# A change to a kernel

A Trainium2 kernel in raw Bass. Each change is traced through the code before it is run; then its result is given, and at the end why.

## The inputs

The reference program's inputs, by name, type and shape:

~~~text
x: float32 [4, 512, 512]
ctx_1024: float32 [4, 512, 256]
L0_xattn_Wq: float32 [128, 256]
L0_xattn_bq: float32 [128]
L0_xattn_Wk: float32 [128, 256]
L0_xattn_bk: float32 [128]
L0_ffn_ln1_w: float32 [512]
L0_ffn_ln2_w: float32 [512]
L0_ffn_wq: float32 [512, 2048]
L0_ffn_wk: float32 [512, 2048]
L0_ffn_wv: float32 [512, 2048]
L0_ffn_wo: float32 [2048, 512]
L0_ffn_gate_w: float32 [16, 512]
L0_ffn_eg_w: float32 [16, 352, 512]
L0_ffn_eu_w: float32 [16, 352, 512]
L0_ffn_ed_w: float32 [16, 512, 352]
L0_ffn_sg_w: float32 [704, 512]
L0_ffn_su_w: float32 [704, 512]
L0_ffn_sd_w: float32 [512, 704]
~~~

## The kernel

This version passes the check below. Parts that the changes do not touch are left out, as marked.

~~~python
import math
from contextlib import ExitStack
import concourse.bass as bass
from concourse import mybir
F32 = mybir.dt.float32
F32R = mybir.dt.float32r
BF16 = mybir.dt.bfloat16
I32 = mybir.dt.int32
U32 = mybir.dt.uint32
ALU = mybir.AluOpType
ACT = mybir.ActivationFunctionType
AX = mybir.AxisListType
P = 128
NB = 4
S = 512
D = 512
DC = D // P
# ... lines 18 to 20 left out
T = NB * S
# ... lines 22 to 25 left out
E = 16
TOPK = 6
I = 352
NSH = 2
NE = E + NSH
IT = [(0, 128), (128, 128), (256, 96)]
SHARED = [3 * P, 2 * P]
REST = NSH * I - sum(SHARED)
assert 2 * REST == P
UNITS = (T * TOPK + E * (P - 1)) // P
GU, DN = 2 * DC * I, len(IT) * D
EW = GU + DN
SGU = [2 * DC * SHARED[0], 2 * DC * SHARED[1] + DC * P]
SAT = [0, SGU[0] + DN]
WARM = EW + SGU[0]
assert SAT[1] + SGU[1] + DN == NSH * EW and WARM + 2 * SGU[1] <= EW + 3 * GU
SLOTS = 3
EARLY_UNITS = 4
CH = 512
HP_CHUNKS = 20
# ... lines 46 to 51 left out
ONE, EARLY = 1, 1
# ... lines 53 to 64 left out
def counting(sem):
    counters = []
# ... lines 67 to 70 left out
def placing(nc, slab):
    place = [slab]
    def at(name, shape, dt=F32):
# ... lines 74 to 92 left out
def cross_attention(nc, sem, following, ps, ident, neg_half, eps, HS, hT, slab, x, ctxT, wqkT, bqk, ln1, spill,
                    row_buf, next_w, ld_next, next_wqk, next_wv, feat_at, qkT, corner):
    with ExitStack() as ctx:
        sb = lambda name, shape, dt=F32: ctx.enter_context(nc.sbuf_tensor(name, shape, dt))
        at = placing(nc, slab)
        space = [at(f"space1_{s}", [P, (ST + 1) * S], F32R) for s in ("hi", "lo")]
        prob = at("prob1", [P, ST, S])
        xT = [at(f"xT_{s}", [P, ST, S], F32R) for s in ("hi", "lo")]
# ... lines 101 to 120 left out
        ld_w, ld_b, ld_x, ld_f = sem("ld_w"), sem("ld_b"), [sem(f"ld_x{u}") for u in range(2)], [sem(f"ld_f{u}") for u in range(2)]
# ... lines 122 to 126 left out
        dve_st1, dve_mv1, pool_x1, pool_c = sem("dve_st1"), sem("dve_mv1"), sem("pool_x1"), sem("pool_c1")
# ... lines 128 to 131 left out
        pool_s1, act_hs, pool_h, dve_h = sem("pool_s1"), sem("act_hs"), sem("pool_h1"), sem("dve_h1")
# ... lines 133 to 158 left out
        def _(sp):
# ... lines 160 to 171 left out
            for n in range(NB):
                u = n % 2
                spill_rows(n)
                if n + 2 < NB:
                    sp.wait_ge(spilled[u], 16)
                    for i in range(ST):
                        sp.wait_ge(act_hs, ST * n + i + 1)
                        sp.dma_start(X[u][:, i, :], x[n + 2][:, i, :]).then_inc(ld_x[u], 16)
# ... lines 180 to 186 left out
        def _(pool):
            done = [0]
            def step(out, a, b, op):
                done[0] += 1
                nc.gpsimd.tensor_tensor(out, a, b, op).then_inc(pool_c, 1)
                pool.wait_ge(pool_c, done[0])
            def deviation(k, ready):
# ... lines 194 to 197 left out
                nc.gpsimd.tensor_tensor(shift[:, k, :], shift[:, k, :], rstd[:, k, :], ALU.mult).then_inc(ready, 1)
# ... lines 199 to 210 left out
            def low_feat(n):
                pool.wait_ge(act_f, n + 1)
                nc.gpsimd.tensor_tensor(feat_s[1], feat[n % 2], feat_s[0].bitcast(F32), ALU.subtract).then_inc(pool_f, 1)
            def normed(n):
# ... lines 215 to 217 left out
                for i in range(ST):
# ... lines 219 to 221 left out
                    nc.gpsimd.tensor_tensor(h_row(n, i), h_row(n, i), ln1b[:], ALU.mult).then_inc(pool_h, 1)
# ... lines 223 to 238 left out
            nc.gpsimd.tensor_tensor(next_wv[1], next_raw[1], next_wv[0].bitcast(F32), ALU.subtract).then_inc(pool_v, 1)
# ... lines 240 to 242 left out
        def _(pe):
# ... lines 244 to 291 left out
            def normed_rows(n):
# ... lines 293 to 296 left out
                for i in range(ST):
                    if n < NB - 2:
                        pe.wait_ge(pool_h, ST * n + i + 1)
                    else:
                        pe.wait_ge(dve_h, ST * (n - NB + 2) + i + 1)
# ... lines 302 to 357 left out
        def _(act):
            def high_of_tiles(hi, kind, n):
                for i in range(ST):
                    act.wait_ge(pe_t, tile(kind, n) + i + 1)
                    nc.scalar.copy(hi(i), bank(kind, n, i)[:].rearrange("p (j t) -> p j t", j=ST)).then_inc(act_t, 1)
            def high_feat(n):
# ... lines 364 to 366 left out
                nc.scalar.copy(feat_s[0], feat[n % 2]).then_inc(act_f, 1)
# ... lines 368 to 395 left out
            rows = lambda n: lambda i: hT[0][:, :, (ST * n + i) * P:(ST * n + i + 1) * P]
# ... lines 397 to 400 left out
            nc.scalar.copy(w_s[0][:], w_raw[:]).then_inc(act_w, 1)
# ... lines 402 to 427 left out
            nc.scalar.copy(next_wqk[0], next_raw[0]).then_inc(act_nw, 1)
            act.wait_ge(ld_next[1], 16)
            act.wait_ge(pool_f, LAST)
            nc.scalar.copy(next_wv[0], next_raw[1]).then_inc(act_v, 1)
# ... lines 432 to 437 left out
        def _(dve):
            def statistics(n):
                dve.wait_ge(ld_x[n % 2], 16 if n < 2 else 16 * (1 + ST))
# ... lines 441 to 445 left out
            def low_of_tiles(lo, hi, kind, n):
                for i in range(ST):
                    dve.wait_ge(act_t, tile(kind, n) + i + 1)
                    nc.vector.tensor_tensor(lo(i), bank(kind, n, i)[:].rearrange("p (j t) -> p j t", j=ST),
                                            hi(i).bitcast(F32), ALU.subtract).then_inc(dve_t, 1)
            def normed(n):
                dve.wait_ge(pool_x1, n + 1)
                for i in range(ST):
# ... lines 454 to 456 left out
                    nc.vector.scalar_tensor_tensor(out=h_row(n, i), in0=HS[:, row], scalar=rms[:, n % 2, i:i + 1],
                                                   in1=ln1b[:], op0=ALU.mult, op1=ALU.mult).then_inc(dve_h, 1)
            def low_qk1(n):
                for m in range(2):
                    dve.wait_ge(act_qk, 2 * n + m + 1)
                    nc.vector.scalar_tensor_tensor(out=qkT[1][:, m, :], in0=ps_qk[m][:], scalar=bias[:, m:m + 1],
                                                   in1=qkT[0][:, m, :].bitcast(F32), op0=ALU.add,
                                                   op1=ALU.subtract).then_inc(dve_qk, 1)
# ... lines 465 to 467 left out
            def add_mixed(n, between=None):
                for i in range(ST):
                    dve.wait_ge(pe_m, ST * n + i + 1)
                    nc.vector.tensor_tensor(X[n % 2][:, i, :], bank("m", n, i)[:], X[n % 2][:, i, :], ALU.add).then_inc(dve_x1, 1)
# ... lines 472 to 480 left out
            rows = lambda part, n: lambda i: hT[part][:, :, (ST * n + i) * P:(ST * n + i + 1) * P]
# ... lines 482 to 486 left out
            nc.vector.tensor_tensor(w_s[1][:], w_raw[:], w_s[0][:].bitcast(F32), ALU.subtract).then_inc(dve_w, 1)
            dve.wait_ge(act_f, 1)
            nc.vector.tensor_tensor(feat_s[1], feat[0], feat_s[0].bitcast(F32), ALU.subtract).then_inc(dve_f, 1)
# ... lines 490 to 492 left out
            for n in range(NB):
# ... lines 494 to 499 left out
                if n == 0:
                    low_of_tiles(*both(xT), "x", 0)
# ... lines 502 to 506 left out
                if n:
                    low_of_tiles(*both(xT), "x", n)
                if n + 1 < NB:
                    low_qk1(n + 1)
                low_of_tiles(*both(aT), "a", n)
            normed(NB - 2)
            dve.wait_ge(act_nw, 1)
            nc.vector.tensor_tensor(next_wqk[1], next_raw[0], next_wqk[0].bitcast(F32), ALU.subtract).then_inc(dve_nw, 1)
            add_mixed(LAST)
            low_of_tiles(*row_parts(NB - 2), "h", NB - 2)
            next_qk(0)
            normed(LAST)
            next_qk(1)
            low_of_tiles(*row_parts(LAST), "h", LAST)
def attention_counters(sem):
    counters, count = counting(sem)
    for name in ("pool_hi", "pool_lo", "pe_qk", "act_qk", "dve_qk", "pe_v", "act_v", "dve_v", "pe_s", "dve_mask", "dve_max", "act_exp",
                 "pe_t", "act_t", "dve_t", "pe_o", "act_o", "dve_o", "dve_ri", "pe_w", "dve_acc", "chunk_high", "chunk_low"):
        count(name)
    return counters
# ... lines 527 to 533 stand in the diff
                   whole, split_w):
    STEPS = 2 * NB
    VG = TT // 2
    with ExitStack() as ctx:
        sb = lambda name, shape, dt=F32: ctx.enter_context(nc.sbuf_tensor(name, shape, dt))
        at = placing(nc, slab)
        pT = [at(f"pT_{s}", [P, ST, S], F32R) for s in ("hi", "lo")]
        oT = [at(f"oT_{s}", [P, S], F32R) for s in ("hi", "lo")]
        chunk_raw = [at(f"chunk_raw{k}", [P, CH]) for k in range(2)]
        chunk_hi = [at(f"chunk_hi{k}", [P, CH], F32R) for k in range(2)]
        v_hi = at("v_hi", [P, NB * (ST - 1), 2 * HD], F32R)
        prob = [at(f"prob_{i}", [P, (i + 1) * P]) for i in range(ST)]
        v_s = [v_hi, sb("v_lo", [P, NB * (ST - 1), 2 * HD], F32R)]
        v_last = sb("v_last", [P, NB, 2 * HD])
        p_last = sb("p_last", [P, P])
        wqk_s = [[w.rearrange("p (m c n) -> p m c n", m=2, c=DC) for w in pair] for pair in (wqk_0, wv_or_qk)]
        wv_s = [w.rearrange("p (c n) -> p c n", c=DC) for w in wv_or_qk]
        wo_s = [sb(f"wo_{s}", [P, 2, D], F32R) for s in ("hi", "lo")]
        negmax = sb("negmax", [P, 2, ST])
        rsum = sb("rsum", [P, 2, ST])
        rinv = sb("rinv", [P, 2, ST])
        zero = sb("zero", [P, 1])
        ps_t, ps_p, ps_w = ps[2:4], ps[4:6], ps[6:8] + ps[2:4]
        ps_s = [ps_p[1], ps_p[0], ps[1], ps[0]]
# ... lines 558 to 563 left out
        pool_0 = sem("pool_0")
        (pool_hi, pool_lo, pe_qk, act_qk, dve_qk, pe_v, act_v, dve_v, pe_s, dve_mask, dve_max, act_exp,
         pe_t, act_t, dve_t, pe_o, act_o, dve_o, dve_ri, pe_w, dve_acc, chunk_high, chunk_low) = counters
# ... lines 567 to 576 left out
        def _(sp):
# ... lines 578 to 581 left out
            def store_chunk(g, c, more=True):
                k, turn = c % 2, HP_CHUNKS // 2 * g + c // 2
# ... lines 584 to 587 left out
                sp.wait_ge(chunk_stored[k], 32 * turn + 32)
# ... lines 589 to 606 left out
        def _(pool):
            def split(r, dst, done):
                nc.gpsimd.tensor_tensor(dst[0], raw[r], zero[:].to_broadcast([P, 1024]), ALU.add).then_inc(pool_hi, 1)
                pool.wait_ge(pool_hi, ONE + done + 1)
                nc.gpsimd.tensor_tensor(dst[1], raw[r], dst[0].bitcast(F32), ALU.subtract).then_inc(pool_lo, 1)
            def split_chunk(g, c):
                k, turn = c % 2, HP_CHUNKS // 2 * g + c // 2
                pool.wait_ge(ld_chunk[k], 16 * turn + 16)
                nc.gpsimd.tensor_tensor(chunk_hi[k][:], chunk_raw[k][:], zero[:].to_broadcast([P, CH]), ALU.add).then_inc(chunk_high, 1)
                pool.wait_ge(chunk_high, ONE + HP_CHUNKS * g + c + 1)
                nc.gpsimd.tensor_tensor(chunk_raw[k][:].bitcast(F32R), chunk_raw[k][:], chunk_hi[k][:].bitcast(F32),
                                        ALU.subtract).then_inc(chunk_low, 1)
            nc.gpsimd.memset(zero[:], 0.0).then_inc(pool_0, 1)
            pool.wait_ge(pool_0, 1)
            for buf in oT + wo_s:
                nc.gpsimd.memset(buf[:].bitcast(F32), 0.0).then_inc(pool_0, 1)
            for buf in pT:
                nc.gpsimd.memset(buf[:].bitcast(F32), 0.0).then_inc(pool_0, 1)
            nc.gpsimd.memset(rinv[:], 0.0).then_inc(pool_0, 1)
# ... lines 626 to 645 left out
        def _(pe):
# ... lines 647 to 655 left out
            def pair(g, last=False):
# ... lines 657 to 668 left out
                for s in range(STEPS):
# ... lines 670 to 672 left out
                    more = s + 1 < STEPS or not last
# ... lines 674 to 683 left out
                    if s == 0:
                        pe.wait_ge(pool_0, 8)
# ... lines 686 to 729 left out
        def _(act):
# ... lines 731 to 733 left out
            def pair(g, last=False):
                for v in range(VG):
# ... lines 736 to 738 left out
                    nc.scalar.copy(v_s[0][:, v_split(v), :], ps_p[v % 2][:, v_width(v)].rearrange("p (k n) -> p k n", n=2 * HD)).then_inc(act_v, 1)
                for s in range(STEPS):
                    n = STEPS * g + s
                    if s == 0:
                        act.wait_ge(pool_0, 8)
# ... lines 744 to 748 left out
                    more = s + 1 < STEPS or not last
# ... lines 750 to 761 left out
                    nc.scalar.copy(oT[0][:], ps_o[:]).then_inc(act_o, 1)
# ... lines 763 to 766 left out
        def _(dve):
# ... lines 768 to 775 left out
            def add_output(s, n):
                dve.wait_ge(dve_ri, ONE + n)
                dve.wait_ge(dve_acc, ONE + ST * n)
                for i in range(ST):
# ... lines 780 to 782 left out
                    nc.vector.scalar_tensor_tensor(out=hs, in0=ps_w[i][:], scalar=rinv[:, (s - 1) % 2, i:i + 1],
                                                   in1=hs, op0=ALU.mult, op1=ALU.add).then_inc(dve_acc, 1)
            def pair(g, last=False):
                for v in range(VG):
                    dve.wait_ge(act_v, ONE + VG * g + v + 1)
                    nc.vector.tensor_tensor(v_s[1][:, v_split(v), :], ps_p[v % 2][:, v_width(v)].rearrange("p (k n) -> p k n", n=2 * HD),
                                            v_s[0][:, v_split(v), :].bitcast(F32), ALU.subtract).then_inc(dve_v, 1)
                for s in range(STEPS):
                    n = STEPS * g + s
                    more = s + 1 < STEPS or not last
                    if s == 0:
                        dve.wait_ge(pool_0, 8)
                    for k, i in enumerate(TILES):
                        dve.wait_ge(pe_s, ONE + ST * n + k + 1)
                        diagonal = ps_s[i][:, i * P:(i + 1) * P]
                        nc.vector.tensor_tensor(diagonal, diagonal, causal[:], ALU.add).then_inc(dve_mask, 1)
# ... lines 799 to 804 left out
                    for k, i in enumerate(TILES):
# ... lines 806 to 808 left out
                        nc.vector.tensor_tensor(pT[1][:, 0:split, w], ps_t[k % 2][:, 0:split * P].rearrange("p (j t) -> p j t", t=P),
                                                pT[0][:, 0:split, w].bitcast(F32), ALU.subtract).then_inc(dve_t, 1)
# ... lines 811 to 815 left out
                    nc.vector.tensor_tensor(oT[1][:], ps_o[:], oT[0][:].bitcast(F32), ALU.subtract).then_inc(dve_o, 1)
# ... lines 817 to 820 left out
def normed_again(nc, sem, ps, ident, neg_half, eps, HS, hT, logits, rows, pad_rows, ln2, gateT, spill, warm, split_w):
    NG = TT // ST
    with ExitStack() as ctx:
        sb = lambda name, shape, dt=F32: ctx.enter_context(nc.sbuf_tensor(name, shape, dt))
# ... lines 825 to 840 left out
        act_sq, pool_c, pool_r = sem("act_sq3"), sem("pool_c3"), sem("pool_r3")
        dve_h, pe_t, act_t, dve_t = sem("dve_h3"), sem("pe_t3"), sem("act_t3"), sem("dve_t3")
# ... lines 843 to 846 left out
        def _(sp):
# ... lines 848 to 852 left out
            for half in range(2):
                sp.dma_start(warm[:, half * EW:half * EW + SGU[0]].bitcast(F32), split_w[half][:, 0:SGU[0]]).then_inc(ld_w, 16)
            for pad in pad_rows:
                sp.dma_start(pad, zeros[:]).then_inc(padded, 16)
            for g in range(NG):
                sp.wait_ge(dve_h, ST * (g + 1))
                sp.dma_start(rows[g], norm[g % 2][:]).then_inc(stored[g % 2], 16)
# ... lines 860 to 867 left out
        def _(pool):
            done = [0]
            def step(out, a, b, op):
                done[0] += 1
                nc.gpsimd.tensor_tensor(out, a, b, op).then_inc(pool_c, 1)
                pool.wait_ge(pool_c, done[0])
# ... lines 874 to 974 left out
def shared_expert(nc, sem, following, ps, ident, HS, hT, logits, token_of, weight_of, expert_of, base_of, ends_of,
                  slab, warm, ring, split_w, out, stored, first_rows, rows, ld_rows, ld_ring, added, begin):
    NBLK = T // S
    STEPS = NSH * NBLK
    NI = len(IT)
    with ExitStack() as ctx:
        sb = lambda name, shape, dt=F32: ctx.enter_context(nc.sbuf_tensor(name, shape, dt))
        at = placing(nc, slab + 4 * WARM)
        gate_up = lambda w, k: w[:, 0:2 * DC * SHARED[k]].rearrange("p (m c i) -> p m c i", m=2, c=DC)
# ... lines 984 to 991 left out
        free = [w[:].rearrange("p h n -> p (h n)") for w in first_rows]
# ... lines 993 to 997 left out
        before = sb("before", [P, P], BF16)
# ... lines 999 to 1020 left out
        ps_g, ps_u, ps_d, ps_r, ps_c = ps[0:2], ps[2:4], ps[4:6], ps[6], ps[7]
# ... lines 1022 to 1028 left out
        ld_dn, ld_gu, pool_0 = sem("ld_dn4"), sem("ld_gu4"), sem("pool_04")
        pe_g, pe_u, act_s, dve_p, act_h, dve_h = (sem(k) for k in ("pe_g", "pe_u", "act_s", "dve_p", "act_h4", "dve_h4"))
        pe_d, dve_acc = sem("pe_d"), sem("dve_acc4")
# ... lines 1032 to 1038 left out
        def _(sp):
            def load_down(k):
                for half in range(2):
                    sp.dma_start(wdn_s[half][:].rearrange("p c n -> p (c n)").bitcast(F32),
                                 split_w[half][:, SAT[k] + SGU[k]:SAT[k] + SGU[k] + DN]).then_inc(ld_dn, 16)
            def load_ring(half, columns):
                first = NSH * EW
                sp.dma_start(ring[:, half * EW + columns.start:half * EW + columns.stop].bitcast(F32),
                             split_w[half][:, first + columns.start:first + columns.stop]).then_inc(ld_ring, 16)
            load_down(0)
            for half in range(2):
                sp.dma_start(wgu_1[half][:].bitcast(F32), split_w[half][:, SAT[1]:SAT[1] + SGU[1]]).then_inc(ld_gu, 16)
            sp.wait_ge(pe_u, NI * NBLK)
            load_ring(0, slice(0, EW))
            load_ring(1, slice(0, GU))
            sp.wait_ge(pe_d, ST * NBLK)
# ... lines 1055 to 1058 left out
            sp.wait_ge(pe_u, NI * STEPS)
# ... lines 1060 to 1065 left out
        def _(pool):
            nc.gpsimd.memset(ones[:], 1.0).then_inc(pool_0, 1)
            nc.gpsimd.iota(count[:], pattern=[[1, P]], base=0, channel_multiplier=0,
                           allow_small_or_imprecise_dtypes=True).then_inc(pool_0, 1)
            nc.gpsimd.iota(token[:], pattern=[[P, TT]], base=1, channel_multiplier=1,
                           allow_small_or_imprecise_dtypes=True).then_inc(pool_0, 1)
            nc.gpsimd.iota(spare[:], pattern=[[0, 1]], base=T + 1, channel_multiplier=1,
                           allow_small_or_imprecise_dtypes=True).then_inc(pool_0, 1)
            nc.gpsimd.memset(step_of[:], float(2 * EW)).then_inc(pool_0, 1)
            pool.wait_ge(pool_0, 5)
            nc.gpsimd.memset(step_of[:].rearrange("p (a b) -> p a b", b=3)[:, :, 2:3], -float(4 * EW)).then_inc(pool_0, 1)
            nc.gpsimd.affine_select(out=before[:], in_=ones[:], compare_op=ALU.is_gt, fill=0.0, base=0,
                                    pattern=[[1, P]], channel_multiplier=-1).then_inc(pool_0, 1)
# ... lines 1079 to 1087 left out
            for k in range(begin.shape[-1]):
                nc.gpsimd.dma_start(begin[:, k:k + 1], ident[:, 0:1]).then_inc(added, 16)
            pool.wait_ge(dve_tt, 1)
            for u in range(EARLY_UNITS):
                nc.gpsimd.indirect_dma_start(first_rows[u % 2][:, u // 2, :], None, rows,
                                             bass.IndirectOffsetOnAxis(ap=token_of[:, u:u + 1], axis=0),
                                             bounds_check=T + P - 1, oob_is_err=True).then_inc(ld_rows[u % 2], 16)
        @block.tensor
        def _(pe):
# ... lines 1097 to 1107 left out
            def down(n):
                if n % NBLK == 0:
                    pe.wait_ge(ld_dn, 32 * (n // NBLK + 1))
                pe.wait_ge(dve_h, NI * (n + 1))
                for i in range(ST):
                    if ST * n + i >= 2:
                        pe.wait_ge(dve_acc, ST * n + i - 1)
                    for c in range(NI):
                        h_hi, h_lo = [h[:, c, i * P:(i + 1) * P] for h in hh[n % 2]]
                        w_hi, w_lo = [x[:, c, :] for x in wdn_s]
                        if rest(n, c):
                            nc.tensor.matmul(ps_d[i % 2][:], h_hi, w_hi, start=False, stop=False)
                            last = nc.tensor.matmul(ps_d[i % 2][:], h_hi[0:REST], w_lo[0:REST], start=False, stop=True)
                        else:
                            last = matmul3(nc, ps_d[i % 2][:], (h_hi, h_lo), (w_hi, w_lo), c == 0, c == NI - 1)
                    last.then_inc(pe_d, 1)
                    into_table(n + 1, NI + i)
            for n in range(STEPS):
# ... lines 1126 to 1128 left out
                for c in range(NI):
                    q = NI * n + c
                    if q >= 2:
                        pe.wait_ge(dve_p, q - 1)
                    if rest(n, c):
# ... lines 1134 to 1140 left out
                        last.then_inc(pe_u, 1)
# ... lines 1142 to 1144 left out
                    for m, bank in enumerate((ps_g[q % 2], ps_u[q % 2])):
# ... lines 1146 to 1148 left out
                        last.then_inc((pe_g, pe_u)[m], 1)
# ... lines 1150 to 1157 left out
                if n == 1:
                    pe.wait_ge(dve_r, PICKED)
                    pe.wait_ge(pool_0, 7)
# ... lines 1161 to 1165 left out
        def _(act):
# ... lines 1167 to 1181 left out
            for n in range(STEPS):
                for c in range(NI):
                    q = NI * n + c
                    if rest(n, c):
                        act.wait_ge(pe_u, q + 1)
                    else:
                        act.wait_ge(pe_g, q + 1 - max(0, n - NBLK))
                    if q:
                        act.wait_ge(dve_p, q)
                    if rest(n, c):
                        nc.scalar.activation(silu[0:REST, :], ps_u[q % 2][REST:P, :], ACT.Silu).then_inc(act_s, 1)
                    else:
                        nc.scalar.activation(silu[:], ps_g[q % 2][:], ACT.Silu).then_inc(act_s, 1)
                    act.wait_ge(dve_p, q + 1)
                    w = REST if rest(n, c) else P
                    nc.scalar.copy(hh[n % 2][0][0:w, c, :], prod[0:w, :]).then_inc(act_h, 1)
# ... lines 1198 to 1202 left out
        def _(dve):
            done = [0]
            def step(ins):
                done[0] += 1
                ins.then_inc(dve_c, 1)
                dve.wait_ge(dve_c, done[0])
            def running(a, b, src, axis, size):
                at = lambda x, lo, hi: x[:, lo:hi, :] if axis == 1 else x[:, :, lo:hi]
# ... lines 1211 to 1217 left out
            def logits_less_maximum():
                step(nc.vector.tensor_reduce(mx[:], logits[:], AX.X, ALU.max))
                nc.vector.tensor_tensor(tmp[:], logits[:], wide(mx[:]), ALU.subtract).then_inc(dve_r, 1)
# ... lines 1221 to 1251 left out
            def place_blocks(ends):
# ... lines 1253 to 1256 left out
                nc.vector.tensor_reduce(unit[:, 1:2], over[:], AX.X, ALU.add).then_inc(dve_unit, 1)
# ... lines 1258 to 1270 left out
            def split_slots():
# ... lines 1272 to 1279 left out
                nc.vector.tensor_tensor(values[:, :, :, 2], share, share_hi.bitcast(F32), ALU.subtract).then_inc(dve_r, 1)
# ... lines 1281 to 1284 left out
            def columns(n, slot, some=range(RING)):
# ... lines 1286 to 1292 left out
                for b in some:
                    r, t = divmod(RING * k + b, TT)
                    nc.vector.scalar_tensor_tensor(out=in_column[b][:], in0=count[:].unsqueeze(1).to_broadcast([P, 3, P]),
                                                   scalar=column[:, t, r:r + 1],
                                                   in1=values[:, t, r, :].unsqueeze(2).to_broadcast([P, 3, P]),
                                                   op0=ALU.is_equal, op1=ALU.mult).then_inc(dve_column, 1)
            ahead = lambda n, c: 1 if at_slot.get((n, c), 0) else 0
            dve.wait_ge(pool_0, 7)
            logits_less_maximum()
            for n in range(STEPS):
                for c in range(NI):
                    w = REST if rest(n, c) else P
                    q = NI * n + c
                    dve.wait_ge(act_s, q + 1)
                    dve.wait_ge(pe_u, q + 1)
                    if q:
                        dve.wait_ge(dve_h, q)
                    nc.vector.tensor_tensor(prod[0:w, :], ps_u[q % 2][0:w, :], silu[0:w, :], ALU.mult).then_inc(dve_p, 1)
                    columns(n, c, range(ahead(n, c)))
                    dve.wait_ge(act_h, q + 1)
                    low = hh[n % 2][0][REST:P, c, :] if rest(n, c) else hh[n % 2][1][:, c, :]
                    nc.vector.tensor_tensor(low, prod[0:w, :], hh[n % 2][0][0:w, c, :].bitcast(F32), ALU.subtract).then_inc(dve_h, 1)
# ... lines 1315 to 1339 left out
            empty = tmp[:].rearrange("p t e -> p (t e)")[:, 0:UNITS]
            step(nc.vector.tensor_scalar(empty, ps_table[:, 0:UNITS], 0.0, None, ALU.is_equal))
            step(nc.vector.tensor_scalar(empty, empty, spare[:], None, ALU.mult))
            nc.vector.scalar_tensor_tensor(out=token_of[:], in0=empty, scalar=-1.0, in1=ps_table[:, 0:UNITS],
                                           op0=ALU.add, op1=ALU.add).then_inc(dve_tt, 1)
            step(nc.vector.tensor_copy(weight_of[:], ps_table[:, P:P + UNITS]))
            nc.vector.tensor_tensor(weight_of[:], ps_table[:, 2 * P:2 * P + UNITS], weight_of[:], ALU.add).then_inc(dve_tt, 1)
            dve.wait_ge(dve_acc, ST * (STEPS - 1))
            for i in range(ST):
                add_down(nc, dve, STEPS - 1, i, HS, ps_d, pe_d, dve_acc, NBLK)
def add_down(nc, dve, n, i, HS, ps_d, pe_d, dve_acc, NBLK):
    t = n % NBLK * ST + i
    dve.wait_ge(pe_d, ST * n + i + 1)
    hs = HS[:, t * D:(t + 1) * D]
    nc.vector.tensor_tensor(hs, ps_d[i % 2][:], hs, ALU.add).then_inc(dve_acc, 1)
def routed_experts(nc, sem, counters, ps, ident, token_of, weight_of, expert_of, base_of, ends_of, rows, ring, xg, ld_x, ld_ring,
                   added, begin, stored, split_w, out):
    NI = len(IT)
    PIECES = 8
    PIECE = EW // PIECES
    LOADED, PER_EXPERT = 48, 16 * 2 * PIECES
    assert EW % PIECES == 0
    TURNS = (UNITS - 5) // 2
    assert UNITS == 2 * TURNS + 5
    FIRST = 16 * begin.shape[-1]
    STORED = 16 * (NB - 1 + ST)
    with ExitStack() as ctx:
        sb = lambda name, shape, dt=F32: ctx.enter_context(nc.sbuf_tensor(name, shape, dt))
        sb("ring_rest", [P, SLOTS * 2 * EW - EW - 3 * GU], F32R)
        xT = [[sb(f"xT5_{q}{s}", [P, DC, P], F32R) for s in ("hi", "lo")] for q in range(2)]
        hT = [sb(f"hT5_{s}", [P, NI, P], F32R) for s in ("hi", "lo")]
# ... lines 1371 to 1382 stand in the diff
            sp.wait_ge(stored, STORED)
            for e in range(1, E):
                if e >= SLOTS:
                    done = sp.value_load(ends_of[0:1, e - SLOTS:e - SLOTS + 1], min_val=0, max_val=UNITS)
                    sp.wait_ge(pe_d, ONE + done)
                sp.wait_ge(ld_ring, LOADED + PER_EXPERT * (e - 1))
                for half in range(2):
                    for k in range(PIECES):
                        at, source = (e % SLOTS * 2 + half) * EW + k * PIECE, (NSH + e) * EW + k * PIECE
                        sp.dma_start(ring[:, at:at + PIECE].bitcast(F32), split_w[half][:, source:source + PIECE]).then_inc(ld_ring, 16)
            sp.wait_ge(ld_ring, LOADED + PER_EXPERT * (E - 1))
# ... lines 1394 to 1401 stand in the diff
                                             compute_op=ALU.add).then_inc(added, 16)
# ... lines 1403 to 1412 stand in the diff
                    pool.wait_ge(dve_y, ONE + m - 2)
                    pool.wait_ge(added, FIRST + 16 * (m - 3))
                if gathers:
                    take_waits(2 * m - 3)
                if scatters:
# ... lines 1418 to 1453 stand in the diff
                pe.wait_ge(ld_ring, PER_EXPERT * expert + LOADED)
                pe.wait_ge(dve_x, ONE + n + 1)
                for m, (bank, done) in enumerate(((ps_g, pe_g), (ps_u, pe_u))):
                    for j in range(DC):
                        last = matmul3(nc, bank[:, 0:I], [x[:, j, :] for x in xT[q]], weights(at, (m * DC + j) * I, I),
                                       j == 0, j == DC - 1)
                    last.then_inc(done, 1)
            def products(n):
                pe.wait_ge(dve_p, ONE + n + 1)
# ... lines 1463 to 1524 stand in the diff
                if before:
                    weigh(n - 1, 1 - q)
# ... lines 1527 to 1546 stand in the diff
        sb = lambda name, shape, dt=F32: ctx.enter_context(nc.sbuf_tensor(name, shape, dt))
        sem = lambda name: ctx.enter_context(nc.semaphore(name))
        spill = nc.dram_tensor("x1_spill", [NB, P, ST, D], F32, kind="Internal").ap()
        rows = nc.dram_tensor("normed_rows", [T + P, D], F32, kind="Internal").ap()
        tiled = lambda a: a[0:T, :].rearrange("(b t p) n -> b p t n", p=P, b=NB)
        pads = lambda a: [a[T + k * P:T + (k + 1) * P, :] for k in range(1)]
        ident = sb("ident", [P, P])
        causal = sb("causal", [P, P])
        neg_half = sb("neg_half", [P, ST])
        eps = sb("eps", [P, 2, ST])
        ps = [ctx.enter_context(nc.psum_tensor(f"ps{k}", [P, 512], F32)) for k in range(8)]
        constants(nc, sem, ident, causal, neg_half, eps)
        split_w = nc.dram_tensor("split_weights", [2, P, CHUNKS * CH], F32, kind="Internal").ap()
        token_of = sb("token_of", [P, UNITS], U32)
        weight_of = sb("weight_of", [P, UNITS])
        expert_of = sb("expert_of", [1, UNITS], I32)
        base_of = sb("base_of", [1, UNITS], I32)
        ends_of = sb("ends_of", [1, E], I32)
        xg = [sb(f"xg{q}", [P, 2, D]) for q in range(2)]
        begin = sb("begin", [P, 3])
        ld_xg, ld_ring, added, stored = [sem(f"ld_xg{q}") for q in range(2)], sem("ld_ring"), sem("added"), sem("stored")
        reserved = sb("slab", [P, EW + 3 * GU], F32R)
# ... lines 1569 to 1571 left out
        with ExitStack() as stream:
            HS = stream.enter_context(nc.sbuf_tensor("HS", [P, TT * D], F32))
            hT = [stream.enter_context(nc.sbuf_tensor(f"hT_{s}", [P, DC, T], F32R)) for s in ("hi", "lo")]
            with ExitStack() as early:
# ... lines 1576 to 1579 left out
                corner = nc.alloc_sbuf_tensor_at("corner", [P, 2, P], F32, offset=slab + 4 * (EW + 3 * GU - 2 * P))
                raw = [w[:].rearrange("p h n -> p (h n)") for w in xg]
                ld_raw = [sem(f"ld_raw{r}") for r in range(2)]
                of_attention = attention_counters(sem)
                cross_attention(nc, sem, of_attention, ps, ident, neg_half, eps, HS, hT, slab, x, ctxT, wqkT, bqk, ln1, spill,
                                xg, (wqk[0], wv[0]), ld_raw, wqk_0, wv_or_qk, feat_at, qkT, corner)
                self_attention(nc, sem, of_attention, ps, ident, causal, HS, hT, slab, raw, ld_raw, wqk_0, wv_or_qk, qkT, corner, wqk, wv, wo,
                               whole, split_w)
            logits = stream.enter_context(nc.sbuf_tensor("logits", [P, TT, E], F32))
            normed_again(nc, sem, ps, ident, neg_half, eps, HS, hT, logits, tiled(rows), pads(rows) + pads(out), ln2, gateT, spill,
                         warm, split_w)
            of_routed = routed_counters(sem)
            shared_expert(nc, sem, of_routed, ps, ident, HS, hT, logits, token_of, weight_of, expert_of, base_of, ends_of,
                          slab, warm, ring, split_w, tiled(out), stored, xg, rows, ld_xg, ld_ring, added, begin)
        routed_experts(nc, sem, of_routed, ps, ident, token_of, weight_of, expert_of, base_of, ends_of, rows, ring, xg, ld_xg, ld_ring,
                       added, begin, stored, split_w, out)
def kernel(**inputs):
    import numpy as np
    import concourse.bacc as bacc
    from concourse.bass_utils import run_bass_kernel_spmd
    a = {k: np.asarray(v) for k, v in inputs.items()}
    w = lambda name: a["L0_ffn_" + name]
    chunks = lambda m: m.reshape(-1, P, m.shape[-1]).transpose(1, 0, 2)
    experts_of = lambda e, s: np.concatenate([w(e), w(s).reshape(NSH, I, D)])
    down = np.concatenate([w("ed_w").transpose(0, 2, 1), w("sd_w").T.reshape(NSH, I, D)])
# ... lines 1605 to 1611 stand in the diff
    half = lambda lo, hi: [m[:, :, lo:hi].reshape(P, -1) for m in (sg, su)]
    rows_of = lambda lo, hi: chunks(sd[lo:hi]).reshape(P, -1)
    ends = slice(NSH * I - REST, NSH * I)
    shared = np.concatenate([*half(0, SHARED[0]), rows_of(0, SHARED[0]), *half(SHARED[0], sum(SHARED)),
                             np.concatenate([su[:, :, ends], sg[:, :, ends]], axis=2).reshape(P, -1),
                             rows_of(SHARED[0], sum(SHARED)), np.concatenate([sd[ends], sd[ends]])], axis=1)
    whole = np.concatenate([shared, whole[:, 0:E].reshape(P, E * EW)], axis=1)
    whole = np.concatenate([whole, np.zeros((P, (CHUNKS + 2) * CH - NE * EW), np.float32)], axis=1)
    cycled = lambda m: np.concatenate([m, m[0:1]])
    arrays = {
        "x": a["x"].reshape(NB, ST, P, D).transpose(0, 2, 1, 3),
        "ctxT": a["ctx_1024"].transpose(0, 2, 1).reshape(NB, CC, P, S).transpose(0, 2, 1, 3),
        "wqkT": np.stack([chunks(a["L0_xattn_Wq"].T), chunks(a["L0_xattn_Wk"].T)], axis=1),
        "bqk": np.stack([a["L0_xattn_bq"], a["L0_xattn_bk"]], axis=1),
        "ln1": w("ln1_w"),
        "ln2": w("ln2_w"),
        "wqk": cycled(qk.transpose(3, 2, 0, 1, 4).reshape(H, P, 2 * DC * HD)),
        "wv": cycled(w("wv").reshape(DC, P, HP, 2 * HD).transpose(2, 1, 0, 3).reshape(HP, P, DC * 2 * HD)),
        "wo": w("wo").reshape(HP, 2, P, D).transpose(0, 2, 1, 3).reshape(HP, P, 2 * D),
        "gateT": chunks(w("gate_w").T),
        "whole": whole.reshape(P, CHUNKS + 2, CH).transpose(1, 0, 2),
# ... lines 1633 to 1636 left out
    out = nc.dram_tensor("out", (T + P, D), F32, kind="ExternalOutput").ap()
    program(nc, *args, out)
    r = run_bass_kernel_spmd(nc, [arrays], core_ids=[0])
    return r.results[0]["out"][0:T].reshape(NB, S, D)
~~~

## The check

Each version is built for the chip and then run in the instruction-level simulator with its race detector on. The run must end, and the outputs must be finite and agree with the reference within bounds. A version can fail by a data race, a semaphore race, a deadlock, NaN or inf, wrong values, a read of memory that it has not written, or a refusal by the build. The simulator fills memory that was never written with NaN and refuses most reads of bytes that still belong to an earlier tile.

## Change 1, to the kernel above

~~~diff
--- before.py
+++ after.py
@@ -527,7 +527,7 @@
 def routed_counters(sem):
     counters, count = counting(sem)
     for name in ("pool_c5", "pe_x", "act_x", "dve_x", "pe_g5", "pe_u5", "act_s5", "dve_p5", "pe_h5", "act_h5", "dve_h5",
-                 "pe_d5", "dve_y", "dve_i"):
+                 "pe_d5", "dve_y", "dve_i", "dve_turned"):
         count(name)
     return counters
 def self_attention(nc, sem, counters, ps, ident, causal, HS, hT, slab, raw, ld_raw, wqk_0, wv_or_qk, qkT, corner, wqk, wv, wo,
@@ -1371,12 +1371,21 @@
         silu = sb("silu5", [P, I])
         prod = sb("prod5", [P, NI * P])
         y = [sb(f"y{q}", [P, D]) for q in range(2)]
-        gidx = [sb(f"gidx{q}", [P, 1], U32) for q in range(2)]
+        gidx = [sb(f"gidx{q}", [P, 1 + 3 * q], U32) for q in range(2)]
+        tokens = sb("tokens5", [P, UNITS])
+        group = sb("group5", [P, 1])
+        quarter_of = sb("quarter_of", [P, UNITS, 4], U32)
         sidx = [sb(f"sidx{q}", [P, 1], U32) for q in range(2)]
         carry = sb("carry5", [P, 1])
-        ps_g, ps_u, ps_x, ps_h, ps_d = ps[0], ps[1], ps[2:4], ps[4], ps[5:7]
+        ps_g, ps_u, ps_x, ps_h, ps_d, ps_q = ps[0], ps[1], ps[2:4], ps[4], ps[5:7], ps[7]
+        quarters = rows.rearrange("r (a n) -> (r a) n", a=4)
+        turned_rows = lambda q: [ps_x[0][:].rearrange("p (c t j) -> p t c j", c=DC, t=4),
+                                 ps_x[1][:].rearrange("p (t c j) -> p t c j", t=4, c=DC)][q]
+        of_parts = lambda x: x[:].rearrange("p c (t j) -> p t c j", t=4)
         pool_0 = sem("pool_05")
-        (pool_c, pe_x, act_x, dve_x, pe_g, pe_u, act_s, dve_p, pe_h, act_h, dve_h, pe_d, dve_y, dve_i) = counters
+        (pool_c, pe_x, act_x, dve_x, pe_g, pe_u, act_s, dve_p, pe_h, act_h, dve_h, pe_d, dve_y, dve_i,
+         dve_turned) = counters
+        act_tokens, pe_tokens, dve_quarters = sem("act_tokens"), sem("pe_tokens"), sem("dve_quarters")
         block = ctx.enter_context(nc.Block())
         @block.sync
         def _(sp):
@@ -1394,8 +1403,14 @@
         @block.gpsimd
         def _(pool):
             def gather(q):
-                nc.gpsimd.indirect_dma_start(xg[q][:, 0, :], None, rows, bass.IndirectOffsetOnAxis(ap=gidx[q][:], axis=0),
-                                             bounds_check=T + P - 1, oob_is_err=True).then_inc(ld_x[q], 16)
+                if q == 0:
+                    nc.gpsimd.indirect_dma_start(xg[0][:, 0, :], None, rows, bass.IndirectOffsetOnAxis(ap=gidx[0][:], axis=0),
+                                                 bounds_check=T + P - 1, oob_is_err=True).then_inc(ld_x[0], 16)
+                    return
+                for t in range(4):
+                    nc.gpsimd.indirect_dma_start(xg[1][:, 0, t * P:(t + 1) * P], None, quarters,
+                                                 bass.IndirectOffsetOnAxis(ap=gidx[1][:, t:t + 1], axis=0),
+                                                 bounds_check=4 * (T + P) - 1, oob_is_err=True).then_inc(ld_x[1], 16)
             def scatter(q):
                 nc.gpsimd.indirect_dma_start(out, bass.IndirectOffsetOnAxis(ap=sidx[q][:], axis=0), y[q][:], None,
                                              bounds_check=T + P - 1, oob_is_err=True,
@@ -1403,10 +1418,15 @@
             def take_waits(done):
                 pool.wait_ge(pool_c, ONE + done)
                 nc.gpsimd.tensor_tensor(carry[:], ident[:, 0:1], ident[:, 0:1], ALU.add).then_inc(pool_c, 1)
-            def step(m, q, scatters=True, gathers=True):
+            def step(m, turn, q, scatters=True, gathers=True):
                 if gathers:
                     pool.wait_ge(dve_i, ONE + m - 1)
-                    pool.wait_ge(pe_x, ONE + m + 1)
+                    if m < 4:
+                        pool.wait_ge(pe_x, ONE + m + 1)
+                    elif q == 0:
+                        pool.wait_ge(pe_x, ONE + turn + 3)
+                    else:
+                        pool.wait_ge(dve_turned, ONE + turn - 1)
                     take_waits(2 * m - 4)
                     gather(q)
                 if scatters:
@@ -1418,36 +1438,49 @@
                     scatter(1 - q)
             nc.gpsimd.memset(carry[:], 0.0).then_inc(pool_0, 1)
             nc.gpsimd.memset(prod[:, I:NI * P], 0.0).then_inc(pool_0, 1)
-            pool.wait_ge(pool_0, 2)
+            for a in range(4):
+                nc.gpsimd.memset(group[32 * a:32 * a + 32, :], float(a)).then_inc(pool_0, 1)
+            pool.wait_ge(pool_0, 6)
             pool.wait_ge(added, FIRST)
             for m in range(2, 4):
                 if m == 3:
                     pool.wait_ge(stored, STORED)
-                step(m, m % 2, scatters=m > 2)
+                step(m, 1, m % 2, scatters=m > 2)
             with pool.Fori(2, TURNS + 1) as g:
                 for q in range(2):
-                    step(2 * g + q, q)
+                    step(2 * g + q, g, q)
             for m in range(2 * TURNS + 2, UNITS + 3):
-                step(m, m % 2, gathers=m + 2 < UNITS)
+                step(m, m // 2, m % 2, gathers=m + 2 < UNITS)
             pool.wait_ge(added, FIRST + 16 * UNITS)
         @block.tensor
         def _(pe):
             def transposed(landed, q, half=0):
                 pe.wait_ge(ld_x[q], 16 * landed)
-                for j in range(DC):
-                    last = nc.tensor.transpose(ps_x[q][:, j * P:(j + 1) * P], xg[q][:, half, j * P:(j + 1) * P], ident[:])
+                by_tile = xg[q][:, half, :].rearrange("p (a c i) -> p c a i", a=4, c=DC)
+                for c in range(DC):
+                    last = nc.tensor.transpose(ps_x[q][:, c * P:(c + 1) * P], by_tile[:, c], ident[:])
                 last.then_inc(pe_x, 1)
+            def token_quarters():
+                pe.wait_ge(act_tokens, 1)
+                for t in range(4):
+                    lanes = ident[:, 32 * t:32 * t + 32].unsqueeze(1).to_broadcast([P, 4, 32])
+                    last = nc.tensor.matmul(ps_q[:, t * UNITS:(t + 1) * UNITS], lanes, tokens[:], start=True, stop=True)
+                last.then_inc(pe_tokens, 1)
             def base(n):
                 return pe.value_load(base_of[0:1, bass.ds(n, 1)], min_val=0, max_val=(SLOTS - 1) * 2 * EW)
             def weights(at, columns, size):
                 return [ring[:, bass.ds(at + (half * EW + columns), size)] for half in range(2)]
-            def down(at, n, q, weighed=True):
+            def down(at, n, q, weighed=True, between=None):
                 if weighed:
                     pe.wait_ge(dve_y, ONE + n - 1)
                 pe.wait_ge(dve_h, ONE + n + 1)
+                found = None
                 for c in range(NI):
+                    if between and c == NI - 1:
+                        found = between()
                     last = matmul3(nc, ps_d[q][:], [h[:, c, :] for h in hT], weights(at, GU + c * D, D), c == 0, c == NI - 1)
                 last.then_inc(pe_d, 1)
+                return found
             def expert(n):
                 return pe.value_load(expert_of[0:1, bass.ds(n, 1)], min_val=0, max_val=E - 1)
             def gate_up(at, expert, n, q):
@@ -1463,62 +1496,82 @@
                 for c in range(NI):
                     last = nc.tensor.transpose(ps_h[:, c * P:(c + 1) * P], prod[:, c * P:(c + 1) * P], ident[:])
                 last.then_inc(pe_h, 1)
-            def step(n, turn, q, half=0, rows=True, following=True, weighed=True):
+            def places(n, following=True):
+                return (base(n), base(n + 1), expert(n + 1)) if following else (base(n),)
+            def step(n, turn, q, half=0, rows=True, following=True, weighed=True, found=None, between=None):
                 if rows:
                     transposed(turn + 2, q, half)
-                own = base(n)
-                if following:
-                    at, its_expert = base(n + 1), expert(n + 1)
+                own, *after = found or places(n, following)
                 products(n)
                 if following:
-                    gate_up(at, its_expert, n + 1, 1 - q)
-                down(own, n, q, weighed)
+                    gate_up(*after, n + 1, 1 - q)
+                return down(own, n, q, weighed, between)
             for q in range(2):
                 transposed(EARLY_UNITS // 2, q)
             first, its_expert = base(0), expert(0)
             gate_up(first, its_expert, 0, 0)
+            token_quarters()
             pe.wait_ge(pool_0, 2)
             for n in range(2):
                 step(n, 0, n, half=1, weighed=False)
             with pe.Fori(1, TURNS + 1) as g:
-                for q in range(2):
-                    step(2 * g + q, g, q)
+                found = step(2 * g, g, 0, between=lambda: places(2 * g + 1))
+                step(2 * g + 1, g, 1, rows=False, found=found)
             for n in range(2 * TURNS + 2, UNITS):
-                step(n, n // 2, n % 2, rows=n + 2 < UNITS, following=n + 1 < UNITS)
+                step(n, n // 2, n % 2, rows=n % 2 == 0 and n + 2 < UNITS, following=n + 1 < UNITS)
         @block.scalar
         def _(act):
-            def high_rows(n, q):
-                act.wait_ge(pe_x, ONE + n + 1)
-                nc.scalar.copy(xT[q][0][:], ps_x[q][:].rearrange("p (j t) -> p j t", j=DC)).then_inc(act_x, 1)
-            def step(n, q, more=True):
+            def high_rows(n, turn, q):
+                if n < 4:
+                    act.wait_ge(pe_x, ONE + n + 1)
+                    nc.scalar.copy(xT[q][0][:], ps_x[q][:].rearrange("p (j t) -> p j t", j=DC)).then_inc(act_x, 1)
+                    return
+                if q == 0:
+                    act.wait_ge(pe_x, ONE + turn + 3)
+                else:
+                    act.wait_ge(dve_turned, ONE + turn - 1)
+                nc.scalar.copy(of_parts(xT[q][0]), turned_rows(q)).then_inc(act_x, 1)
+            def step(n, turn, q, more=True):
                 act.wait_ge(pe_g, ONE + n + 1)
                 act.wait_ge(dve_p, ONE + n)
                 nc.scalar.activation(silu[:], ps_g[:, 0:I], ACT.Silu).then_inc(act_s, 1)
                 if more:
-                    high_rows(n + 2, q)
+                    high_rows(n + 2, turn + 1, q)
                 act.wait_ge(pe_h, ONE + n + 1)
                 nc.scalar.copy(hT[0][:], ps_h[:, 0:NI * P].rearrange("p (c t) -> p c t", c=NI)).then_inc(act_h, 1)
+            nc.scalar.copy(tokens[:], token_of[:]).then_inc(act_tokens, 1)
             for q in range(2):
-                high_rows(q, q)
+                high_rows(q, 0, q)
             for n in range(2):
-                step(n, n)
+                step(n, 0, n)
             with act.Fori(1, TURNS + 1) as g:
                 for q in range(2):
-                    step(2 * g + q, q)
+                    step(2 * g + q, g, q)
             for n in range(2 * TURNS + 2, UNITS):
-                step(n, n % 2, more=n + 2 < UNITS)
+                step(n, n // 2, n % 2, more=n + 2 < UNITS)
         @block.vector
         def _(dve):
+            def turn_rows(n, turn):
+                dve.wait_ge(ld_x[1], 32 + 64 * (turn - 1))
+                dve.wait_ge(act_x, ONE + n - 1)
+                dve.wait_ge(dve_x, ONE + n - 1)
+                nc.vector.transpose(ps_x[1][:], xg[1][:, 0, :]).then_inc(dve_turned, 1)
             def low_rows(n, q):
                 dve.wait_ge(act_x, ONE + n + 1)
-                nc.vector.tensor_tensor(xT[q][1][:], ps_x[q][:].rearrange("p (j t) -> p j t", j=DC),
-                                        xT[q][0][:].bitcast(F32), ALU.subtract).then_inc(dve_x, 1)
+                if n < 4:
+                    nc.vector.tensor_tensor(xT[q][1][:], ps_x[q][:].rearrange("p (j t) -> p j t", j=DC),
+                                            xT[q][0][:].bitcast(F32), ALU.subtract).then_inc(dve_x, 1)
+                    return
+                nc.vector.tensor_tensor(of_parts(xT[q][1]), turned_rows(q), of_parts(xT[q][0]).bitcast(F32),
+                                        ALU.subtract).then_inc(dve_x, 1)
             def weigh(n, q):
                 dve.wait_ge(added, FIRST + 16 * (n - 1))
                 nc.vector.tensor_copy(sidx[q][:], token_of[:, bass.ds(n, 1)])
                 dve.wait_ge(pe_d, ONE + n + 1)
                 nc.vector.tensor_scalar(y[q][:], ps_d[q][:], weight_of[:, bass.ds(n, 1)], None, ALU.mult).then_inc(dve_y, 1)
-            def step(n, q, before=True, gathers=True, more=True):
+            def step(n, turn, q, before=True, gathers=True, more=True):
+                if q and more and n >= 2:
+                    turn_rows(n + 2, turn + 1)
                 dve.wait_ge(act_s, ONE + n + 1)
                 dve.wait_ge(pe_u, ONE + n + 1)
                 nc.vector.tensor_tensor(prod[:, 0:I], ps_u[:, 0:I], silu[:], ALU.mult).then_inc(dve_p, 1)
@@ -1527,20 +1580,29 @@
                 if more:
                     low_rows(n + 2, q)
                 if gathers:
-                    nc.vector.tensor_copy(gidx[q][:], token_of[:, bass.ds(n + 4, 1)]).then_inc(dve_i, 1)
+                    if q == 0:
+                        nc.vector.tensor_copy(gidx[0][:], token_of[:, bass.ds(n + 4, 1)]).then_inc(dve_i, 1)
+                    else:
+                        nc.vector.tensor_copy(gidx[1][:], quarter_of[:, bass.ds(n + 4, 1), :].rearrange("p u t -> p (u t)")).then_inc(dve_i, 1)
                 dve.wait_ge(act_h, ONE + n + 1)
                 nc.vector.tensor_tensor(hT[1][:], ps_h[:, 0:NI * P].rearrange("p (c t) -> p c t", c=NI),
                                         hT[0][:].bitcast(F32), ALU.subtract).then_inc(dve_h, 1)
             dve.wait_ge(added, FIRST)
             for q in range(2):
                 low_rows(q, q)
+            dve.wait_ge(pool_0, 6)
+            dve.wait_ge(pe_tokens, 1)
+            nc.vector.tensor_scalar(quarter_of[:].rearrange("p u t -> p t u"),
+                                    ps_q[:, 0:4 * UNITS].rearrange("p (t u) -> p t u", t=4), 4.0, group[:, 0:1],
+                                    ALU.mult, ALU.add).then_inc(dve_quarters, 1)
+            dve.wait_ge(dve_quarters, 1)
             for n in range(2):
-                step(n, n, before=n > 0)
+                step(n, 0, n, before=n > 0)
             with dve.Fori(1, TURNS) as g:
                 for q in range(2):
-                    step(2 * g + q, q)
+                    step(2 * g + q, g, q)
             for n in range(2 * TURNS, UNITS):
-                step(n, n % 2, gathers=n + 4 < UNITS, more=n + 2 < UNITS)
+                step(n, n // 2, n % 2, gathers=n + 4 < UNITS, more=n + 2 < UNITS)
             weigh(UNITS - 1, (UNITS - 1) % 2)
 def program(nc, x, ctxT, wqkT, bqk, ln1, ln2, wqk, wv, wo, gateT, whole, out):
     with ExitStack() as ctx:
@@ -1605,7 +1667,7 @@
     down = np.concatenate([down, np.zeros((NE, len(IT) * P - I, D), np.float32)], axis=1)
     gu = np.stack([experts_of("eg_w", "sg_w"), experts_of("eu_w", "su_w")], axis=1)
     qk = np.stack([w("wq").reshape(DC, P, H, HD), w("wk").reshape(DC, P, H, HD)])
-    gu = gu.transpose(0, 1, 3, 2).reshape(NE, 2, DC, P, I).transpose(3, 0, 1, 2, 4).reshape(P, NE, GU)
+    gu = gu.transpose(0, 1, 3, 2).reshape(NE, 2, 4, DC, 32, I).transpose(2, 4, 0, 1, 3, 5).reshape(P, NE, GU)
     whole = np.concatenate([gu, down.reshape(NE, len(IT), P, D).transpose(2, 0, 1, 3).reshape(P, NE, DN)], axis=2)
     sg, su = (chunks(w(k).T) for k in ("sg_w", "su_w"))
     sd = w("sd_w").T
~~~

### Trace

1. Hunks in order.
- Counters: `dve_turned` is added.
- Buffers: `gidx[1]` becomes [P, 4]; `tokens`, `group`, `quarter_of` and `ps_q` (bank 7) are new, as are the views `quarters`, `turned_rows`, `of_parts` and three semaphores.
- Pool: `gather(1)` becomes four indirect DMAs on `ld_x[1]`; `step` waits change from unit 4 on; four memsets of `group` raise `pool_0` to 6.
- PE: strided `by_tile` transposes, `token_quarters`, register loads moved into `down`; odd rows are no longer transposed in the loop.
- ACT: `high_rows` waits on `pe_x` or `dve_turned`.
- DVE: `turn_rows` into `ps_x[1]` (bank 3), new `low_rows` views, a `quarter_of` build, new `gidx[1]` copies.
- Host: `gu` is reordered.

2. Constants: UNITS = (12288 + 2032)//128 = 111 and TURNS = 53. `ps_q` uses 4·111 = 444 columns, inside a 512-column bank. Banks 0 to 6 belong to `ps_g` through `ps_d`, so bank 7 is free in this phase.

3. Is `quarter_of` right? Column m of `lanes` picks token 32t + m%32, so `ps_q[m, t*UNITS+u]` is that token. Times 4 plus `group` (m//32) gives the quarter-row index, at most 4·2175 + 3 = 8703, equal to the bound `4 * (T + P) - 1`. The values are exact in fp32. The four `start=True` matmuls use disjoint columns and none accumulates. ACT writes `tokens` before `act_tokens`; `dve.wait_ge(pool_0, 6)` and `pe_tokens` cover `group` and `ps_q`; `dve_quarters` covers the later reads. Closed.

4. Does the layout agree? Partition 32a+j of `xg[1]`, column 128t+32c+i, holds element 128a+32c+i of token 32t+j. The Trainium skill's Vector page states that the Vector transpose works on independent 32×32 blocks, so output partition 32a+i at (t, c, j) holds that element for token 32t+j. `turned_rows(1)` reads (t c j). On the even path, `by_tile[:, c]` puts (a, i) on partitions and tokens on columns. The host reshape (4, DC, 32) with `transpose(2, 4, 0, 1, 3, 5)` puts (a, i) on partitions and c in columns. All three match, and the 4-byte PSUM output is a permitted Vector write.

5. Load counts. `ld_x[1]` starts this phase with 32 expected from units 1 and 3. Unit 5 adds 64, and `turn_rows(5, 2)` waits for 32 + 64 = 96. Unit 7's gather (m = 5, turn 2) waits `dve_turned` ONE+1, after that transpose, so only one group of four is in flight and the full count is waited for. Last: `turn_rows(109, 54)` waits 32 + 64·53, and odd units 5 to 109 number 53. Closed.

6. `pe_x` counts. Units 0 to 3 give 4 and unit 4 makes 5. Pool m = 4 waits ONE+2+3 = ONE+5; ACT for unit 4 waits ONE+5. The last, unit 110, needs ONE+58; 4 + 54 = 58. `transposed(56, 0)` waits 896 = 32 + 16·54. Counts close, and `gidx[1]` is rewritten only after `turn_rows` has seen all four landings.

7. Deadlock? DVE step n turns unit n+2, whose gather at Pool m = n needs `dve_i` from step n-2 and the transpose from step n-2. Pool's preceding scatter needs `dve_y` for n-3. No cycle. The conditions `m < 4` and `n >= 2` are applied to loop values inside `Fori`; how the builder resolves them is not printed, and they are taken here as meaning what they say.

8. Bank 3: `turn_rows(n)` waits `act_x` ONE+n-1 and `dve_x` ONE+n-1, so both readers of unit n-2 are finished. `low_rows` comes after `act_x`, which follows `dve_turned`. Closed.

9. The removed PE transpose also carried an ordering. Who guards `xT[1][0]` against being overwritten while the matmuls of the previous odd unit read it? Formerly `high_rows(n + 2, q)` waited `pe_x` ONE+n+3. That transpose is issued in PE step n, after `gate_up` of unit n in step n-1. The Trainium skill's TensorE page states that matmuls start and complete in program order, so that count proved every gate and up matmul of unit n was done.

10. The new wait for odd units is `act.wait_ge(dve_turned, ONE + turn - 1)`. Take ACT step n = 3, which writes unit 5 into `xT[1][0]`. Its waits are `pe_g` ONE+4, `dve_p` ONE+3 and `dve_turned` ONE+1. `gate_up` for unit 3 runs the `ps_g` matmuls, increments `pe_g`, then runs the `ps_u` matmuls reading the same `xT[1]`, and increments `pe_u`. So `pe_g` ONE+4 leaves 12 up matmuls outstanding, if `matmul3` is three products per j.

11. Does another wait cover the up matmuls? `dve_p` ONE+3 is unit 2's product, needing only `pe_u` of unit 2. `turn_rows(5, 2)` opens DVE step 3, ahead of `dve.wait_ge(pe_u, ONE + n + 1)`; its waits are `ld_x[1]`, `act_x` ONE+4 and `dve_x` ONE+4, all of which concern rows, not matmul reads. Unit 5's gather at m = 3 waits `pe_x` ONE+4, reached in PE step 1, before `gate_up(3)` in step 2; Pool's earlier steps wait on nothing later in PE. ACT's last `pe_h` wait, for unit 2, comes from `products(2)`, also before `gate_up(3)`.

12. Therefore ACT's `nc.scalar.copy(of_parts(xT[q][0]), turned_rows(q))` for unit 5 and PE's up matmuls of unit 3 touch the same SBUF with nothing ordering them. It repeats at unit 7 and every later odd unit. The low half is safe: `low_rows` follows DVE's `pe_u` wait in the same step. The even path is safe, since it still waits `pe_x`.

13. Weighing: addressing, counts, banks and layout hold. The missing order on `xT[1][0]` exists on every schedule and is first met at unit 5. The forecast is a data race between the ScalarE write of the high rows and the TensorE up matmuls. The register comparisons of step 7 remain a lesser uncertainty.

Verdict before the run: it fails with a data race (chance of passing: 6 in 100).

### Result

The version was refused by the build.

~~~text
AssertionError: matmul: the stationary operand (lhsT) lowers to [[1024, 128], [128, 4], [1, 32]], which must be a [K, M] pattern with exactly one free dimension (got 3 dims including the partition dim); slice or rearrange lhsT so its free dims merge (the compiler back end: "RHS AP can only have one free dimension")
  line 1656, in program: routed_experts(nc, sem, of_routed, ps, ident, token_of, weight_of, expert_of, base_of, ends_of, rows, ring, xg, ld_xg, ld_ring,
  line 1455, in routed_experts: @block.tensor
  line 1510, in _: transposed(EARLY_UNITS // 2, q)
  line 1461, in transposed: last = nc.tensor.transpose(ps_x[q][:, c * P:(c + 1) * P], by_tile[:, c], ident[:])
~~~

## Trying a fix

The message concerns `lhsT` of `nc.tensor.transpose`: step 1024 over 128 partitions is an `xg[q]` row of 2·512, then free dimensions [128, 4] and [1, 32]. `by_tile[:, c]` keeps (a, i), which cannot merge. A repair that keeps four transposes per row tile needs 128 outputs at one step. Element 4p + c supplies it; the Vector blocks and the host's `gu` must follow. The same slip stands in `lanes`, [0, 4] then [1, 32]; `y[0]`, unused until `weigh(0)`, can hold the repeated columns. Sixteen narrow transposes per row tile would also serve, but add TensorE work. Steps 10 to 12 found a second fault: odd high rows need the `pe_u` count. Comparisons of loop values, left open in step 7, are confined to plain integers.

~~~diff
--- before.py
+++ after.py
@@ -1380,7 +1380,5 @@
         ps_g, ps_u, ps_x, ps_h, ps_d, ps_q = ps[0], ps[1], ps[2:4], ps[4], ps[5:7], ps[7]
         quarters = rows.rearrange("r (a n) -> (r a) n", a=4)
-        turned_rows = lambda q: [ps_x[0][:].rearrange("p (c t j) -> p t c j", c=DC, t=4),
-                                 ps_x[1][:].rearrange("p (t c j) -> p t c j", t=4, c=DC)][q]
-        of_parts = lambda x: x[:].rearrange("p c (t j) -> p t c j", t=4)
+        by_residue = lambda q, half: xg[q][:, half, :].rearrange("p (k c) -> p c k", c=DC)
         pool_0 = sem("pool_05")
         (pool_c, pe_x, act_x, dve_x, pe_g, pe_u, act_s, dve_p, pe_h, act_h, dve_h, pe_d, dve_y, dve_i,
@@ -1422,10 +1420,10 @@
                 if gathers:
                     pool.wait_ge(dve_i, ONE + m - 1)
-                    if m < 4:
+                    if isinstance(m, int) and m < 4:
                         pool.wait_ge(pe_x, ONE + m + 1)
                     elif q == 0:
                         pool.wait_ge(pe_x, ONE + turn + 3)
                     else:
-                        pool.wait_ge(dve_turned, ONE + turn - 1)
+                        pool.wait_ge(dve_turned, ONE + DC * (turn - 1))
                     take_waits(2 * m - 4)
                     gather(q)
@@ -1457,12 +1455,11 @@
             def transposed(landed, q, half=0):
                 pe.wait_ge(ld_x[q], 16 * landed)
-                by_tile = xg[q][:, half, :].rearrange("p (a c i) -> p c a i", a=4, c=DC)
                 for c in range(DC):
-                    last = nc.tensor.transpose(ps_x[q][:, c * P:(c + 1) * P], by_tile[:, c], ident[:])
+                    last = nc.tensor.transpose(ps_x[q][:, c * P:(c + 1) * P], by_residue(q, half)[:, c, :], ident[:])
                 last.then_inc(pe_x, 1)
             def token_quarters():
-                pe.wait_ge(act_tokens, 1)
+                pe.wait_ge(act_tokens, 2)
                 for t in range(4):
-                    lanes = ident[:, 32 * t:32 * t + 32].unsqueeze(1).to_broadcast([P, 4, 32])
+                    lanes = y[0][:, t * P:(t + 1) * P]
                     last = nc.tensor.matmul(ps_q[:, t * UNITS:(t + 1) * UNITS], lanes, tokens[:], start=True, stop=True)
                 last.then_inc(pe_tokens, 1)
@@ -1523,13 +1520,12 @@
         def _(act):
             def high_rows(n, turn, q):
-                if n < 4:
+                if isinstance(n, int) and n < 4:
                     act.wait_ge(pe_x, ONE + n + 1)
-                    nc.scalar.copy(xT[q][0][:], ps_x[q][:].rearrange("p (j t) -> p j t", j=DC)).then_inc(act_x, 1)
-                    return
-                if q == 0:
+                elif q == 0:
                     act.wait_ge(pe_x, ONE + turn + 3)
                 else:
-                    act.wait_ge(dve_turned, ONE + turn - 1)
-                nc.scalar.copy(of_parts(xT[q][0]), turned_rows(q)).then_inc(act_x, 1)
+                    act.wait_ge(dve_turned, ONE + DC * (turn - 1))
+                    act.wait_ge(pe_u, ONE + n - 1)
+                nc.scalar.copy(xT[q][0][:], ps_x[q][:].rearrange("p (j t) -> p j t", j=DC)).then_inc(act_x, 1)
             def step(n, turn, q, more=True):
                 act.wait_ge(pe_g, ONE + n + 1)
@@ -1541,4 +1537,6 @@
                 nc.scalar.copy(hT[0][:], ps_h[:, 0:NI * P].rearrange("p (c t) -> p c t", c=NI)).then_inc(act_h, 1)
             nc.scalar.copy(tokens[:], token_of[:]).then_inc(act_tokens, 1)
+            nc.scalar.copy(y[0][:].rearrange("p (t a j) -> p t a j", t=4, a=4),
+                           ident[:].rearrange("p (t j) -> p t j", t=4).unsqueeze(2).to_broadcast([P, 4, 4, 32])).then_inc(act_tokens, 1)
             for q in range(2):
                 high_rows(q, 0, q)
@@ -1556,13 +1554,10 @@
                 dve.wait_ge(act_x, ONE + n - 1)
                 dve.wait_ge(dve_x, ONE + n - 1)
-                nc.vector.transpose(ps_x[1][:], xg[1][:, 0, :]).then_inc(dve_turned, 1)
+                for c in range(DC):
+                    nc.vector.transpose(ps_x[1][:, c * P:(c + 1) * P], by_residue(1, 0)[:, c, :]).then_inc(dve_turned, 1)
             def low_rows(n, q):
                 dve.wait_ge(act_x, ONE + n + 1)
-                if n < 4:
-                    nc.vector.tensor_tensor(xT[q][1][:], ps_x[q][:].rearrange("p (j t) -> p j t", j=DC),
-                                            xT[q][0][:].bitcast(F32), ALU.subtract).then_inc(dve_x, 1)
-                    return
-                nc.vector.tensor_tensor(of_parts(xT[q][1]), turned_rows(q), of_parts(xT[q][0]).bitcast(F32),
-                                        ALU.subtract).then_inc(dve_x, 1)
+                nc.vector.tensor_tensor(xT[q][1][:], ps_x[q][:].rearrange("p (j t) -> p j t", j=DC),
+                                        xT[q][0][:].bitcast(F32), ALU.subtract).then_inc(dve_x, 1)
             def weigh(n, q):
                 dve.wait_ge(added, FIRST + 16 * (n - 1))
@@ -1571,5 +1566,5 @@
                 nc.vector.tensor_scalar(y[q][:], ps_d[q][:], weight_of[:, bass.ds(n, 1)], None, ALU.mult).then_inc(dve_y, 1)
             def step(n, turn, q, before=True, gathers=True, more=True):
-                if q and more and n >= 2:
+                if q and more and (not isinstance(n, int) or n >= 2):
                     turn_rows(n + 2, turn + 1)
                 dve.wait_ge(act_s, ONE + n + 1)
@@ -1668,5 +1663,5 @@
     gu = np.stack([experts_of("eg_w", "sg_w"), experts_of("eu_w", "su_w")], axis=1)
     qk = np.stack([w("wq").reshape(DC, P, H, HD), w("wk").reshape(DC, P, H, HD)])
-    gu = gu.transpose(0, 1, 3, 2).reshape(NE, 2, 4, DC, 32, I).transpose(2, 4, 0, 1, 3, 5).reshape(P, NE, GU)
+    gu = gu.transpose(0, 1, 3, 2).reshape(NE, 2, P, DC, I).transpose(2, 0, 1, 3, 4).reshape(P, NE, GU)
     whole = np.concatenate([gu, down.reshape(NE, len(IT), P, D).transpose(2, 0, 1, 3).reshape(P, NE, DN)], axis=2)
     sg, su = (chunks(w(k).T) for k in ("sg_w", "su_w"))
~~~

Both stationary operands now have one free dimension. Partition p of block c holds element 4p + c on the TensorE path, the Vector path and in the host weights. Each Vector group raises `dve_turned` four times, and both waits scale by `DC`. The `pe_u` wait closes the race of steps 10 to 12. The risks are Vector's transpose on a step of 4 into PSUM, the register loads held across `down`, and a fault the early refusal hid. Passing is somewhat likelier than not. Chance of passing: 62 in 100.

The patched version failed with a data race.

~~~text
RaceCondition: Serialization hazard (Pool instruction with Q7 core 2 writing SBUF partitions 32-47 then Pool instruction with Q7 core 0 writing SBUF partitions 32-47): the earlier instruction is Pool instruction #574 and engine Pool is only synchronized with Pool instructions through #572 when the current instruction issues; two Q7 cores both reading, or both writing, the same 16 SBUF partitions at the same time can corrupt data and hang the Pool engine (seen on trn2 hardware). Make the Pool engine wait for the earlier instruction's completion before it issues the current one.
Earlier instruction:
I-8625 :  PL Memset out=[dt.float32@prod5_set+352:[[384, 128], [1, 32]]] mode=Const constant=0  update:S[pool_05]++1
Current instruction:
I-8627 :  PL Memset out=[dt.float32@group5_set+32:[[1, 32], [1, 1]]] mode=Const constant=1065353216  update:S[pool_05]++1
~~~

### A second try, on top of the first

The run shows the matrix operand refusal gone; a Pool hazard it hid now shows. The earlier instruction #574 is the zeroing of `prod5` columns 352 to 383 on 128 partitions, so core 2 writes partitions 32 to 47. The current one is the a = 1 memset of `group`, constant 1065353216 or 1.0, which starts at partition 32, where core 0 takes 32 to 47. Change 1's loop issues it with no wait; Pool is known complete only through #572. The repair must complete both full-width memsets first. Their increments make `pool_0` 2, so one wait for 2 before the loop covers a = 1, 2 and 3. The four group memsets touch disjoint partitions, and the existing wait for 6 divides them from later full-width work; no other printed Pool compute of this phase starts off partition 0.

~~~diff
--- before.py
+++ after.py
@@ -1437,4 +1437,5 @@
             nc.gpsimd.memset(carry[:], 0.0).then_inc(pool_0, 1)
             nc.gpsimd.memset(prod[:, I:NI * P], 0.0).then_inc(pool_0, 1)
+            pool.wait_ge(pool_0, 2)
             for a in range(4):
                 nc.gpsimd.memset(group[32 * a:32 * a + 32, :], float(a)).then_inc(pool_0, 1)
~~~

Before this wait only the two full-width memsets raise `pool_0`, so 2 means both are complete, and nothing waits in a circle. TensorE's wait for 2 keeps its meaning, and the group increments are ordered after the counted ones. The remaining risk lies in what the early Pool stop may have hidden: the stepped Vector transposes, the four-way gather counts, and the register loads inside `down`. The build has accepted them, which raises the odds. Chance of passing: 75 in 100.

The patched version passed the check.

The run confirms that the wait for 2 removes the reported Pool hazard and that the whole patched version passes; it was not run on a chip. The patch cures the faults. It gives up overlap between the full-width memsets and `group`, and the single Vector transpose becomes four. Only the memsets from a = 1 on need it, since a = 0 starts at partition 0 as the full-width ones do. No run tested alone the `pe_u` wait, the integer guards or the sixteen narrow transposes said to "also serve".

## Why change 1 failed

The one-free-dimension rule comes from the builder's message. Before the change each transpose took a contiguous slice of 128 columns, so the stationary operand had one free dimension.

The second fault has its own rule. In a Pool compute instruction the Q7 cores are counted from the start partition of the operand, and two cores must not both read, or both write, the same 16 partitions at once. The Trainium skill's GPSIMD page states that consecutive Pool instructions are not a barrier between cores. Before the change both memsets here covered all partitions from 0, so each core kept to its own.

On a chip. The build refuses this version, so no program exists and nothing reaches a chip.

The trace in hindsight. Step 4 went wrong. It followed `by_tile[:, c]` for its values and never asked whether a matrix instruction may take that pattern as its stationary operand. Step 3 did the same with `lanes`. Writing out the steps and counts would have shown dimensions that do not merge.

Step 3 also took `dve.wait_ge(pool_0, 6)` as enough for `group`. That orders the reader, not the Pool memsets among themselves.

Steps 9 to 12 named a further fault, the high-row copy unordered with the up matmuls. The patched version orders them with `act.wait_ge(pe_u, ONE + n - 1)`. No run shows that fault, since the first try mended it together with the operands.

Step 6's totals, 58 and 896, recount correctly. Step 13's forecast of a data race was wrong about the outcome: the build refused the version first. The race that appeared after the first try was between two Pool memsets, not the one forecast.

To carry over. When a change gives a TensorE transpose or matmul a rearranged or broadcast stationary operand, write out its [step, count] pairs and check that the free dimensions merge into one, before tracing values or order. When it adds a Pool instruction that starts off partition 0, check which core serves each 16 partitions there and in the Pool instructions still in flight.
